# A change to a kernel

A Trainium2 kernel in raw Bass. Each change is traced through the code before it is run; then its result is given, and at the end why.

## The inputs

From the reference program:

~~~python
kernel_name = 'mk_gnn_ffn_d2_gnn_r32_44c3b0'
~~~

The reference program's inputs, by name, type and shape:

~~~text
x: float32 [3125, 256]
src: int32 [53125]
dst: int32 [53125]
edge_attr_64: float32 [53125, 64]
L0_gnn_Wq: float32 [256, 256]
L0_gnn_Wk: float32 [256, 256]
L0_gnn_Wv: float32 [256, 256]
L0_gnn_We: float32 [64, 8]
L0_gnn_Wo: float32 [256, 256]
L0_gnn_bo: float32 [256]
L0_ffn_W1: float32 [256, 1024]
L0_ffn_b1: float32 [1024]
L0_ffn_Wg: float32 [1024, 8]
L0_ffn_bg: float32 [8]
L0_ffn_Wd: float32 [8, 1024, 256]
L0_ffn_bd: float32 [8, 256]
L1_gnn_W1: float32 [256, 256]
L1_gnn_W2: float32 [256, 256]
L1_gnn_b: float32 [256]
L1_ffn_Wr: float32 [256, 8]
L1_ffn_br: float32 [8]
L1_ffn_ln_g: float32 [8, 256]
L1_ffn_ln_b: float32 [8, 256]
L1_ffn_W1: float32 [8, 256, 1024]
L1_ffn_b1: float32 [8, 1024]
L1_ffn_W2: float32 [8, 1024, 256]
L1_ffn_b2: float32 [8, 256]
~~~

## The kernel

This version passes the check below. Parts that the changes do not touch are left out, as marked.

~~~python
from contextlib import ExitStack
import concourse.bass as bass
from concourse import mybir
F32 = mybir.dt.float32
BF16 = mybir.dt.bfloat16
I32 = mybir.dt.int32
ALU = mybir.AluOpType
ACT = mybir.ActivationFunctionType
AX = mybir.AxisListType
N_NODES, D = 3125, 256
N_EDGES, ED = 53125, 64
H, DH = 8, 32
X, C = 8, 1024
P = 125
T = N_NODES // P
G = 5
NG = T // G
# ... lines 18 to 23 stand in the diff
NB1 = (2 * N_NODES + X * (S - 1)) // S
BIG = 1.5e38
MAGIC = 1.5 * 2.0 ** 23
LN_EPS = 1e-5
HALVES = ((0, 112), (112, P))
def previous_use(u, n, per):
    return u - n if u >= n else max(v for v in range(per) if v % n == u % n) - per
class Order:
    def __init__(self, sem):
        self.sem, self.n, self.base = sem, 0, 0
    def link(self, eng, ins):
        ins.then_inc(self.sem, 1)
        self.n += 1
        eng.wait_ge(self.sem, self.base + self.n)
    def turn(self, i, per):
        self.base, self.start, self.per = i * per, self.n, per
    def leave(self, turns):
        assert self.n - self.start == self.per, (self.n - self.start, self.per)
        self.base, self.n = 0, self.start + turns * self.per
def build(nc, x, src, dst, edge_attr_64, L0_gnn_Wq, L0_gnn_Wk, L0_gnn_Wv, L0_gnn_We, L0_gnn_Wo, L0_gnn_bo,
          L0_ffn_W1, L0_ffn_b1, L0_ffn_Wg, L0_ffn_bg, L0_ffn_Wd, L0_ffn_bd, L1_gnn_W1, L1_gnn_W2, L1_gnn_b,
          L1_ffn_Wr, L1_ffn_br, L1_ffn_ln_g, L1_ffn_ln_b, L1_ffn_W1, L1_ffn_b1, L1_ffn_W2, L1_ffn_b2, out):
    top = ExitStack()
    def sb(ctx, name, shape, dt=F32):
        return ctx.enter_context(nc.sbuf_tensor(name, shape, dt))
    def ps(ctx, name, shape, dt=F32):
        return ctx.enter_context(nc.psum_tensor(name, shape, dt))
    def sem(name):
        return top.enter_context(nc.semaphore(name))
    def dram(name, shape, dt=F32):
        return nc.dram_tensor(name, shape, dt, kind="Internal").ap()
    def rows_of_tiles(a):
# ... lines 56 to 62 stand in the diff
        dot_rows = dram("dot_rows", [H, N_EDGES])
        expsum_rows = dram("expsum_rows", [N_EDGES, H])
        f_rows = dram("f_rows", [N_NODES, D])
        run_rows = dram("run_rows", [N_EDGES, D])
        xg0 = dram("xg0", [NB0 * S, D])
        yg0 = dram("yg0", [NB0 * S, D])
        xg1 = dram("xg1", [NB1 * S, D])
        yg1 = dram("yg1", [NB1 * S, D])
        n_sb = sb(top, "n_sb", [P, T, D])
        ident = sb(top, "ident", [128, 128])
        iota_row = sb(top, "iota_row", [P, P])
        before = sb(top, "before", [P, P])
        ones = sb(top, "ones", [128, 128])
        rank8 = sb(top, "rank8", [P, T, X])
        src_i = sb(top, "src_i", [P, J], I32)
        dst_i = sb(top, "dst_i", [P, J], I32)
        dst_f = sb(top, "dst_f", [P, J])
# ... lines 80 to 85 stand in the diff
        src_t = sb(top, "src_t", [P, NK, G], I32)
        base_i = sb(top, "base_i", [1, J], I32)
        logits = sb(top, "logits", [P, T, X])
        gate_b = sb(top, "gate_b", [P, X])
        gate = sb(top, "gate", [P, 2, T])
        slot_i = sb(top, "slot_i", [P, 2, T], I32)
        block_e = sb(top, "block_e", [1, NB1], I32)
        stats = sb(top, "stats", [P, G, 6])
        mean_var = sb(top, "mean_var", [P, G, 2])
        variance = sb(top, "variance", [P, G])
        rstd = sb(top, "rstd", [P, G])
        root_t = sb(top, "root_t", [P, T])
        tile_n = sb(top, "tile_n", [P, G, D])
        exp_par = sb(top, "exp_par", [128, X, KC + 2 * KD])
        b1_0 = sb(top, "b1_0", [128, KC])
        dve_order = Order(sem("dve_order"))
        act_order = Order(sem("act_order"))
        pool_order = Order(sem("pool_order"))
        carrier = sem("carrier")
        def inverse_root(v, y, a, t):
            link = lambda ins: dve_order.link(v, ins)
            link(nc.vector.tensor_scalar(y.bitcast(I32), a.bitcast(I32), 1, None, ALU.logical_shift_right))
            link(nc.vector.tensor_scalar(y.bitcast(I32), y.bitcast(I32), -1.0, float(0x5F3759DF), ALU.mult, ALU.add))
# ... lines 109 to 112 left out
        def normalise(v, src_tile, dst_tile):
            v.sem_inc(carrier, 1)
            for u in range(G):
                last = nc.vector.bn_stats(stats[:, u, :], src_tile(u))
            dve_order.link(v, last)
            v.sem_inc(carrier, 1)
            for u in range(G):
                last = nc.vector.bn_aggr(mean_var[:, u, :], stats[:, u, :])
            dve_order.link(v, last)
            dve_order.link(v, nc.vector.tensor_scalar(variance[:], mean_var[:, :, 1], LN_EPS, None, ALU.add))
            inverse_root(v, rstd[:], variance[:], root_t[:, 0:G])
            for u in range(G):
                last = nc.vector.tensor_scalar(dst_tile(u), src_tile(u), mean_var[:, u, 0:1], rstd[:, u:u + 1],
                                               ALU.subtract, ALU.mult)
# ... lines 127 to 133 left out
        def fetch_turned(tT, psum):
            for b in range(3):
                n = min(4, G * KD - 4 * b)
                last = nc.scalar.activation(tT[:, 4 * b:4 * b + n, :].rearrange("p n c -> p (n c)"),
                                            psum[:, b, 0:n * P], ACT.Copy)
            return last
        sems0 = []
# ... lines 141 to 148 stand in the diff
        s_run, s_runpre, s_rank, s_rankst, s_rankd, s_local, s_localst, s_base = (sem0(n) for n in (
            "runs_counted", "run_prefix_done", "ranks_made", "ranks_stored", "ranks_by_tile", "locals_made", "locals_stored",
            "bases_loaded"))
# ... lines 152 to 161 stand in the diff
            prev_i = sb(st, "prev_i", [P, 1], I32)
            prev_f = sb(st, "prev_f", [P, 1])
            begins = sb(st, "begins", [P, J])
            rank_e = sb(st, "rank_e", [P, J])
            run_pre = sb(st, "run_pre", [P, 1])
            rank_g = sb(st, "rank_g", [NK, G * P])
            base_f = sb(st, "base_f", [NK, G])
            base_g = sb(st, "base_g", [NK, G], I32)
            base_p = sb(st, "base_p", [NK, G])
# ... lines 171 to 175 left out
            OH = 4
            oh_lo = sb(st, "oh_lo0", [P, OH, G, P], BF16)
            oh_hi = sb(st, "oh_hi0", [P, OH, G, T], BF16)
# ... lines 179 to 187 left out
            psQ = ps(st, "psQ0", [128, 2, 512])
# ... lines 189 to 194 left out
            by_tile = lambda a: a[:].rearrange("k (u q) -> k u q", q=P)
# ... lines 196 to 198 left out
            def _(sp):
                dst_p = dst.rearrange("(p j) -> p j", p=P)
                sp.dma_start(dst_i[:], dst_p).then_inc(s_dst, 16)
                sp.wait_ge(s_const, 1)
                sp.dma_start(prev_i[1:P, :], dst_p[0:P - 1, J - 1:J], allow_slow_non_contiguous=True).then_inc(s_dst, 16)
                for i in range(NG):
                    for a, b in HALVES:
                        sp.dma_start(x0[a:b, i * G:(i + 1) * G, :], rows_of_tiles(x)[a:b, i * G:(i + 1) * G, :])\
                          .then_inc(s_xr if i else s_x0, 16)
                    if i == 0:
# ... lines 209 to 215 stand in the diff
                sp.dma_start(rank_g[:], ranks.rearrange("(k e) -> k e", k=NK)).then_inc(s_rankd, 16)
                sp.wait_ge(s_local, 2)
                sp.dma_start(locals_[0:N_EDGES].rearrange("(k e) -> k e", k=NK), local_g[:]).then_inc(s_localst, 16)
                sp.dma_start(locals_[N_EDGES:N_EDGES + G * P].rearrange("(k e) -> k e", k=1), local_g[NK - 1:NK, :])\
                  .then_inc(s_localst, 16)
                sp.dma_start(bases.rearrange("a (k u) -> (a k) u", u=G), base_g[:]).then_inc(s_localst, 16)
                sp.wait_ge(s_localst, 48)
                sp.dma_start(base_i[:], bases).then_inc(s_base, 16)
                with sp.Fori(0, NG) as i:
# ... lines 225 to 234 stand in the diff
                nc.gpsimd.memset(ones[:], 1.0).then_inc(s_const, 1)
                pool_order.link(pool, nc.gpsimd.memset(ident[:], 0.0))
                nc.gpsimd.affine_select(out=ident[:], in_=ident[:], compare_op=ALU.not_equal, fill=1.0, base=0,
                                        pattern=[[-1, 128]], channel_multiplier=1).then_inc(s_const, 1)
                pool_order.link(pool, nc.gpsimd.memset(before[:], 1.0))
                nc.gpsimd.affine_select(out=before[:], in_=before[:], compare_op=ALU.is_gt, fill=0.0, base=0,
                                        pattern=[[1, P]], channel_multiplier=-1).then_inc(s_const, 1)
                nc.gpsimd.iota(iota_row[:], pattern=[[1, P]], base=0, channel_multiplier=0,
# ... lines 243 to 257 stand in the diff
                for n, (a, r) in enumerate(((L1_ffn_b1, "e (c f) -> (e c) f"), (L1_ffn_ln_g, "e (c f) -> (e c) f"),
                                            (L1_ffn_ln_b, "e (c f) -> (e c) f"), (L0_ffn_b1, "(c f) -> c f"))):
                    act.dma_start(par[0:par_rows[n], n, :], a.rearrange(r, f=128)).then_inc(s_par, 16)
                act.wait_ge(s_zero, 1)
                for xg, nb in ((xg0, NB0), (xg1, NB1)):
                    flat = xg.rearrange("(p r) d -> p (r d)", p=128)
# ... lines 264 to 290 stand in the diff
                for n in range(4):
                    last = nc.tensor.transpose(psP[:, par_at[n]:par_at[n] + par_rows[n]], par[0:par_rows[n], n, :],
                                               ident[0:par_rows[n], 0:par_rows[n]])
# ... lines 294 to 300 left out
                pe.sem_inc(s_ohu0, OH)
                pe.wait_ge(s_w0, 48)
                pe.wait_ge(s_rank, 1)
                with pe.Fori(0, NG) as i:
# ... lines 305 to 307 left out
                    for u in range(G):
                        pe.wait_ge(s_qk0e, i * G + previous_use(u, 2, G) + 1 + G)
                        for k in range(KD):
                            last = nc.tensor.matmul(psQ[0:P, u % 2, :], tT[:, u * KD + k, :], w_qkv[:, k, 0:2 * D],
# ... lines 312 to 314 left out
                    for u in range(G):
# ... lines 316 to 320 left out
                        for _ in range(HIST[u]):
                            pe.wait_ge(s_oh0, i * EITER + m + 1)
                            for c in range(G):
                                last = nc.tensor.matmul(psC[0:P, 0:T], oh_lo[:, m % OH, c, :], oh_hi[:, m % OH, c, :],
# ... lines 325 to 333 left out
            def _(v):
                link = lambda ins: dve_order.link(v, ins)
                def norm_group(tiles):
                    normalise(v, lambda u: x0[:, tiles(u), :].rearrange("p a d -> p (a d)"),
# ... lines 338 to 343 stand in the diff
                        nc.vector.tensor_tensor(oh_lo[:, m % OH], iota_row[:].unsqueeze(1).to_broadcast([P, G, P]),
# ... lines 345 to 350 stand in the diff
                nc.vector.tensor_copy(prev_f[:], prev_i[:])
                link(nc.vector.tensor_copy(dst_f[:], dst_i[:]))
                link(nc.vector.tensor_tensor(same[:, 1:J], dst_f[:, 1:J], dst_f[:, 0:J - 1], ALU.is_equal))
# ... lines 354 to 356 left out
                link(nc.vector.tensor_scalar(lo[:], dst_f[:], -float(P // 2), 1.0 / P, ALU.add, ALU.mult))
                link(nc.vector.tensor_scalar(hi[:], lo[:], MAGIC, None, ALU.add))
                link(nc.vector.tensor_scalar(hi[:], hi[:], MAGIC, None, ALU.subtract))
                link(nc.vector.scalar_tensor_tensor(lo[:], hi[:], -float(P), dst_f[:], ALU.mult, ALU.add))
# ... lines 361 to 364 left out
                for n, (a, b) in enumerate(((0, KC), (KC, KC + KD), (KC + KD, KC + 2 * KD))):
                    nc.vector.tensor_copy(exp_par[:, :, a:b], psP[:, par_at[n]:par_at[n] + par_rows[n]]
                                          .rearrange("p (e c) -> p e c", e=X))
# ... lines 368 to 387 stand in the diff
                    norm_group(lambda u: bass.ds((i + 1) * G + u, 1))
                    onehots(i)
                dve_order.leave(NG - 1)
# ... lines 391 to 403 left out
                link(nc.vector.tensor_tensor(pre[:], pre[:], tot[:], ALU.subtract))
                link(nc.vector.tensor_tensor(pre[:], pre[:], psP[0:P, 0:2 * T], ALU.add))
                link(nc.vector.tensor_tensor(idle[:], node_f[:], pre[:, T:2 * T], ALU.subtract))
                link(nc.vector.tensor_scalar(idle[:], idle[:], distinct[:, 0:1], None, ALU.add))
                link(nc.vector.tensor_tensor(pre[:, T:2 * T], pre[:, T:2 * T], idle[:], ALU.subtract))
# ... lines 409 to 413 left out
                link(nc.vector.tensor_copy(end_i[:], pre[:, 0:T]))
        score = sb(top, "score", [P, H, J])
        s_webd, s_ea = sem("we_loaded"), [sem(f"ea{g}_loaded") for g in range(G)]
# ... lines 417 to 437 stand in the diff
            lo = sb(st, "lo", [P, J])
            hi = sb(st, "hi", [P, J])
            src_f = sb(st, "src_f", [P, J])
# ... lines 441 to 446 left out
            psK = ps(st, "psK1", [128, 3, 512])
            block = st.enter_context(nc.Block())
            eav = edge_attr_64.rearrange("(p j) f -> p (j f)", p=P)
            K_SLOT = (0, 1, 0, 1, 2)
            BANKS = ((0, 2), (2, 4), (4, G))
            CH = 112
            CHUNKS = [(a, min(a + CH, J)) for a in range(0, J, CH)]
            turned = qr[:].rearrange("p g u d -> p (g u d)")[:, 0:H * len(CHUNKS) * P]\
# ... lines 455 to 466 stand in the diff
                        for a, b in HALVES:
                            sp.dma_start(ea[a:b, g, :], eav[a:b, bass.ds((i * G * G + g * G) * ED, G * ED)])\
# ... lines 469 to 475 stand in the diff
                    for c, (a, b) in enumerate(CHUNKS):
                        sp.dma_start(dot_rows[heads, a * P:b * P].rearrange("h (t q) -> t h q", q=P),
                                     turned[0:b - a, heads, c, :]).then_inc(s_dst1, 16)
                sp.wait_ge(s_dst1, 2 * 16 * len(CHUNKS))
            @block.gpsimd
            def _(pool):
                with pool.Fori(0, EITER) as i:
                    for g in range(G):
                        pool.wait_ge(s_staged, i * G + g + 1)
                        pool.sem_inc(s_open, 1)
                        for u in range(G):
                            nc.gpsimd.indirect_dma_start(
                                out=qr[:, g, u, :], out_offset=None, in_=q_rows,
                                in_offset=bass.IndirectOffsetOnAxis(ap=src_s[:, g, u:u + 1], axis=0)).then_inc(s_got[g], 16)
# ... lines 490 to 492 left out
            def _(act):
                act.wait_ge(s_webz, 1)
                act.dma_start(we2[0:ED, 0:H], L0_gnn_We).then_inc(s_webd, 16)
                act.dma_start(we2[ED:2 * ED, H:2 * H], L0_gnn_We).then_inc(s_webd, 16)
                act.sem_inc(s_eae, G)
                act.sem_inc(s_esk, G)
# ... lines 499 to 509 stand in the diff
                        act.sem_inc(carrier, 1)
                        stage(bass.ds(i * G + g, 1), g)
                        act.wait_ge(s_ead, i * G + g + 1 + G)
                        nc.scalar.activation(eaT[:, g, 0:2 * P], psE[:, g % 2, 0:2 * P], ACT.Copy)
                        nc.scalar.activation(eaT[0:ED, g, 2 * P:3 * P], psE[0:ED, g % 2, 2 * P:3 * P], ACT.Copy)\
                          .then_inc(s_eae, 1)
                        act.wait_ge(s_es, i * G + g + 1)
                        act.sem_inc(carrier, 1)
                        nc.scalar.activation(score[:, :, bass.ds(i * G * G + g * G, G)].rearrange("p h u -> p u h"),
                                             psS[0:P, g % 2, 0:G * H].rearrange("p (u h) -> p u h", h=H), ACT.Copy)\
                          .then_inc(s_esk, 1)
                for h in range(H):
                    act.wait_ge(s_dT, h + 1)
                    for c, (a, b) in enumerate(CHUNKS):
                        if b - a < CH:
                            nc.scalar.activation(turned[0:CH, h, 0:c, :].rearrange("t c q -> t (c q)"),
                                                 psK[0:CH, h % 3, 0:c * P], ACT.Copy)
                            last = nc.scalar.activation(turned[0:b - a, h, c, :], psK[0:b - a, h % 3, c * P:(c + 1) * P], ACT.Copy)
                    last.then_inc(s_dk, 1)
            @block.tensor
            def _(pe):
                pe.wait_ge(s_cntz, 1)
                pe.wait_ge(s_webd, 32)
# ... lines 533 to 543 stand in the diff
                            w = min(128, G * ED - n * 128)
# ... lines 545 to 550 stand in the diff
                            w = min(128, G * ED - n * 128)
                            last = nc.tensor.matmul(psS[0:P, g % 2, n * 2 * H:n * 2 * H + w // ED * H],
# ... lines 553 to 570 stand in the diff
                                                    skip_group_check=True)
                        last.then_inc(s_ohu, 1)
                nc.tensor.matmul(psC[0:P, 0:T], zb[:], zb[:, 0:T], start=False, stop=True,
                                 skip_group_check=True).then_inc(s_cnt, 1)
                pe.wait_ge(s_free, G + NK)
                for h in range(H):
                    if h >= 3:
                        pe.wait_ge(s_dk, h - 2)
                    for c, (a, b) in enumerate(CHUNKS):
                        last = nc.tensor.transpose(psK[0:b - a, h % 3, c * P:(c + 1) * P], dots[:, h, a:b], ident[0:P, 0:P])
                    last.then_inc(s_dT, 1)
            @block.vector
# ... lines 583 to 594 stand in the diff
                dve_order.link(v, nc.vector.tensor_scalar(hi[:], hi[:], MAGIC, None, ALU.subtract))
                dve_order.link(v, nc.vector.scalar_tensor_tensor(lo[:], hi[:], -float(P), src_f[:], ALU.mult, ALU.add))
# ... lines 597 to 610 stand in the diff
                        at = bass.ds(i * G * G + g * G, G)
                        k_onehots((g + 1) % G, K_SLOT[(g + 1) % G], i + (g + 1) // G)
                        v.wait_ge(s_ohu, i * G + g + 1)
                        nc.vector.tensor_tensor(oh_lo[:, g], iota_row[:].unsqueeze(1).to_broadcast([P, G, P]),
                                                lo[:, at].unsqueeze(2).to_broadcast([P, G, P]), ALU.is_equal)
                        nc.vector.tensor_tensor(oh_hi[:, g], iota_row[:, 0:T].unsqueeze(1).to_broadcast([P, G, T]),
                                                hi[:, at].unsqueeze(2).to_broadcast([P, G, T]), ALU.is_equal).then_inc(s_oh, 1)
                        v.wait_ge(s_got[g], G * 16 * (i + 1))
                        for m, (a, b) in enumerate(BANKS):
                            v.wait_ge(s_kx, (i * G + g) * 3 + m + 1)
                            nc.vector.tensor_tensor(qr[:, g, a:b].rearrange("p u d -> p (u d)"),
                                                    qr[:, g, a:b].rearrange("p u d -> p (u d)"),
                                                    psK[0:P, m, 0:(b - a) * D], ALU.mult).then_inc(s_kfree, 1)
                        v.wait_ge(s_kfree, (i * G + g) * 3 + 6)
                        v.sem_inc(carrier, 1)
# ... lines 626 to 628 left out
                dve_order.link(v, nc.vector.tensor_copy(counts[:, 0, :], psC[0:P, 0:T]))
        for s in sems0:
            nc.release_semaphore(s)
        x_sb = sb(top, "x_sb", [P, T, D])
        carry_on = sb(top, "carry_on", [P, T, P])
        attn = sb(top, "attn", [P, T, H])
        s_next, s_rows, s_cont = sem("next_loaded"), sem("heads_tails"), sem("carry_on_made")
        s_rowsT, s_rowsK, s_lr, s_lrT = (sem(n) for n in ("rows_turned", "rows_kept", "reach_made", "reach_turned"))
        s_dot, s_xback, s_targets, s_m, s_ex, s_sums, s_sumst, s_den, s_over = (sem(n) for n in (
            "dots_loaded", "x_back", "targets_ready", "shifted", "exp_done", "sums_ready", "sums_stored", "sums_gathered", "over_done"))
        with ExitStack() as st:
# ... lines 640 to 646 left out
            first = sb(st, "first", [P, 2, J])
# ... lines 648 to 662 left out
            def _(sp):
                for a, b in HALVES:
# ... lines 665 to 668 left out
                for a, b in HALVES:
                    sp.dma_start(x_sb[a:b], rows_of_tiles(x)[a:b]).then_inc(s_xback, 16)
                sp.wait_ge(s_sums, 1)
                for a, b in HALVES:
# ... lines 673 to 676 left out
            def _(pool):
                nc.gpsimd.iota(carry_on[:], pattern=[[P, T], [1, P]], base=0, channel_multiplier=0,
                               allow_small_or_imprecise_dtypes=True).then_inc(s_targets, 1)
                pool.wait_ge(s_sumst, 32)
                for t in range(T):
                    nc.gpsimd.indirect_dma_start(out=den[:, t, :], out_offset=None, in_=expsum_rows,
                                                 in_offset=bass.IndirectOffsetOnAxis(ap=end_i[:, t:t + 1], axis=0))\
# ... lines 684 to 705 left out
            def _(v):
                link = lambda ins: dve_order.link(v, ins)
# ... lines 708 to 712 left out
                for n, c in ((0, 0), (1, J - 1)):
                    last = nc.vector.tensor_scalar(first[:, n, :], dst_f[:], dst_f[:, c:c + 1], None, ALU.is_equal)
                link(last)
                link(nc.vector.tensor_scalar(first[:], first[:], -1.0, BIG, ALU.add, ALU.mult))
# ... lines 717 to 732 left out
                nc.vector.tensor_tensor(gap[:, 0, 1:P], row[:, LAST, 1:P], row[:, LAST, 0:P - 1], ALU.is_equal)
                nc.vector.tensor_tensor(gap[:, 1, 0:P - 1], row[:, FIRST, 0:P - 1], row[:, FIRST, 1:P], ALU.is_equal)
                link(nc.vector.tensor_tensor(gap[:, 2, 1:P], row[:, FIRST, 1:P], row[:, LAST, 0:P - 1], ALU.is_equal))
# ... lines 736 to 748 left out
                nc.vector.tensor_tensor(rmax[:], score[:], rmax[:], ALU.subtract).then_inc(s_m, 1)
# ... lines 750 to 756 left out
                nc.vector.tensor_scalar(carry_on[:], carry_on[:], key[:, 1:2], None, ALU.is_equal).then_inc(s_cont, 1)
# ... lines 758 to 768 left out
        s_w3, s_agg, s_trA, s_tA, s_trB, s_tB, s_o3, s_n3, s_kept3, s_h3, s_ge3, s_lg3, s_lg3e = (sem(n) for n in (
# ... lines 770 to 772 left out
        with ExitStack() as st:
# ... lines 774 to 787 left out
            def _(sp):
# ... lines 789 to 792 left out
                sp.dma_start(gate_b[:], L0_ffn_bg.partition_broadcast(P)).then_inc(s_w3, 16)
# ... lines 794 to 825 left out
            def _(act):
# ... lines 827 to 842 left out
                def keep_logits(i):
                    act.wait_ge(s_lg3, i + 1)
                    act.sem_inc(carrier, 1)
# ... lines 846 to 896 left out
        def route(name, picks, n_blocks, xg):
            s_pick, s_cum, s_slot, s_block, s_scat = (sem(name + n) for n in (
                "_picked", "_counted", "_slots", "_blocks", "_scattered"))
            with ExitStack() as st:
# ... lines 901 to 917 left out
                s_iota = sem(name + "_iota")
                @block.gpsimd
                def _(pool):
                    nc.gpsimd.iota(step[:], pattern=[[0, X], [S, T]], base=0, channel_multiplier=0,
                                   allow_small_or_imprecise_dtypes=True).then_inc(s_iota, 1)
                    nc.gpsimd.iota(b_of[:], pattern=[[1, n_blocks], [0, X]], base=0, channel_multiplier=0,
                                   allow_small_or_imprecise_dtypes=True).then_inc(s_iota, 1)
                    pool.wait_ge(s_slot, 1)
                    for k in range(picks):
                        for t in range(T):
                            nc.gpsimd.indirect_dma_start(out=xg, out_offset=bass.IndirectOffsetOnAxis(
                                ap=slot_i[:, k, t:t + 1], axis=0), in_=n_sb[:, t, :], in_offset=None).then_inc(s_scat, 16)
# ... lines 930 to 941 left out
                def _(v):
# ... lines 943 to 947 left out
                    nc.vector.tensor_tensor(work[:], logits[:], over_e(0), ALU.subtract).then_inc(s_pick, 1)
# ... lines 949 to 992 left out
        def experts(name, n_blocks, xg, yg, W1, W2, b2, own_w1):
            s_w1c, s_x0 = sem(name + "_common_w1"), [sem(f"{name}_rows{n}") for n in range(2)]
            s_w1 = [sem(f"{name}_w1_{n}_loaded") for n in range(2)] if own_w1 else None
            s_w2 = [sem(f"{name}_w2_{n}_loaded") for n in range(2)]
            s_tr, s_xT, s_h, s_ge, s_y, s_ye, s_yfree, s_yst = (sem(name + n) for n in (
# ... lines 998 to 1000 left out
            with ExitStack() as st:
# ... lines 1002 to 1016 left out
                def _(sp):
# ... lines 1018 to 1021 left out
                    def load_rows_and_w1(b, s, at):
                        sp.wait_ge(s_tr, b + 1)
                        sp.dma_start(xr[s][:], xg[bass.ds(b * S, S), :]).then_inc(s_x0[s], 16)
# ... lines 1025 to 1044 left out
                def _(pool):
                    pool.sem_inc(s_yfree, 2)
                    with pool.Fori(0, turns) as t:
                        for s in range(2):
                            pool.wait_ge(s_ye, t * 2 + s + 1 + 2)
                            pool.sem_inc(carrier, 1)
# ... lines 1051 to 1065 left out
                def _(pe):
                    def turn(t, s):
                        pe.wait_ge(s_x0[s], (t + 1) * 16)
# ... lines 1069 to 1111 left out
                def _(v):
                    def fetch_rows(t, s, order):
                        b = t * 2 + s
                        if own_w1:
                            e = v.value_load(block_e[0:1, order], min_val=0, max_val=X - 1)
                            v.wait_ge(s_ge, b + 1)
                            v.sem_inc(carrier, 1)
# ... lines 1119 to 1148 left out
        s_y0, s_f6, s_f6st = sem("y0_gathered"), sem("f6_ready"), sem("f6_stored")
        with ExitStack() as st:
# ... lines 1151 to 1153 left out
            def _(pool):
                for t in range(T):
                    nc.gpsimd.indirect_dma_start(out=yt[:, t, :], out_offset=None, in_=yg0,
                                                 in_offset=bass.IndirectOffsetOnAxis(ap=slot_i[:, 0, t:t + 1], axis=0))\
# ... lines 1158 to 1174 left out
            def _(sp):
                with sp.Fori(0, NG) as i:
                    sp.wait_ge(s_f6, i + 1)
                    sp.dma_start(rows_of_tiles(f_rows)[:, bass.ds(i * G, G), :], yt[:, bass.ds(i * G, G), :]).then_inc(s_f6st, 16)
                sp.wait_ge(s_f6st, 16 * NG)
        s_st7, s_open7, s_free7, s_acc, s_accst, s_accfree, s_a0 = (sem(n) for n in (
            "indices7_staged", "gathers7_open", "rows7_free", "sums7_ready", "sums7_stored", "sums7_free", "sums7_zeroed"))
        s_got7 = [sem(f"rows7_{g}_gathered") for g in range(G)]
        acc_ctx = ExitStack()
        acc = sb(acc_ctx, "acc7", [P, G, G, D])
        with ExitStack() as st:
# ... lines 1186 to 1189 left out
            def _(act):
                with act.Fori(0, EITER) as i:
                    for g in range(G):
                        act.wait_ge(s_free7, i * G + g + 1)
                        act.sem_inc(carrier, 1)
                        nc.scalar.activation(src_s[:, g, :], src_i[:, bass.ds(i * G * G + g * G, G)], ACT.Copy).then_inc(s_st7, 1)
            @block.gpsimd
            def _(pool):
                with pool.Fori(0, EITER) as i:
                    for g in range(G):
                        pool.wait_ge(s_st7, i * G + g + 1)
                        pool.sem_inc(s_open7, 1)
                        for u in range(G):
                            nc.gpsimd.indirect_dma_start(out=fr[:, g, u, :], out_offset=None, in_=f_rows,
                                                         in_offset=bass.IndirectOffsetOnAxis(ap=src_s[:, g, u:u + 1], axis=0))\
# ... lines 1205 to 1241 left out
        s_w8, s_b8, s_gr, s_bd, s_g8, s_tr8, s_t8, s_e8, s_ef, s_n8, s_tr8n, s_t8n, s_lg8, s_lg8e, s_cs = (sem(n) for n in (
            "w8_loaded", "bias8_loaded", "sums8_gathered", "joined8", "g8_ready", "sums8_turned", "sums8T_ready", "e8_done",
            "e8_fetched", "n8_ready", "n8_turned", "n8T_ready", "logits8_done", "logits8_kept", "carry_staged"))
        s_br = sem("router_bias_loaded")
        with ExitStack() as st:
# ... lines 1247 to 1266 left out
            def _(sp):
# ... lines 1268 to 1270 left out
                sp.dma_start(bn[:], L1_gnn_b.partition_broadcast(P)).then_inc(s_b8, 16)
                sp.dma_start(gate_b[:], L1_ffn_br.partition_broadcast(P)).then_inc(s_br, 16)
# ... lines 1273 to 1276 left out
            def _(pool):
                for t in range(T):
                    nc.gpsimd.indirect_dma_start(out=gr[:, t, :], out_offset=None, in_=run_rows,
                                                 in_offset=bass.IndirectOffsetOnAxis(ap=end_i[:, t:t + 1], axis=0))\
# ... lines 1281 to 1335 left out
            def _(act):
# ... lines 1337 to 1340 left out
                def keep_logits(i):
# ... lines 1342 to 1344 left out
                    act.sem_inc(carrier, 1)
# ... lines 1346 to 1392 left out
        s_y1, s_o11, s_out = [sem(f"y1_{n}_gathered") for n in range(2)], sem("o11_ready"), sem("out_stored")
        with ExitStack() as st:
# ... lines 1395 to 1397 left out
            def _(pool):
                for k in range(2):
                    for t in range(T):
                        nc.gpsimd.indirect_dma_start(out=yt[:, k, t, :], out_offset=None, in_=yg1,
                                                     in_offset=bass.IndirectOffsetOnAxis(ap=slot_i[:, k, t:t + 1], axis=0))\
# ... lines 1403 to 1416 left out
            def _(sp):
                with sp.Fori(0, NG) as i:
                    sp.wait_ge(s_o11, NG + i + 1)
                    sp.dma_start(rows_of_tiles(out)[:, bass.ds(i * G, G), :], x_sb[:, bass.ds(i * G, G), :]).then_inc(s_out, 16)
# ... lines 1421 to 1439 left out
~~~

## The check

Each version is built for the chip and then run in the instruction-level simulator with its race detector on. The run must end, and the outputs must be finite and agree with the reference within bounds. A version can fail by a data race, a semaphore race, a deadlock, NaN or inf, wrong values, a read of memory that it has not written, or a refusal by the build. The simulator fills memory that was never written with NaN and refuses most reads of bytes that still belong to an earlier tile.

## Change 1, to the kernel above

~~~diff
--- before.py
+++ after.py
@@ -18,6 +18,9 @@
 J = N_EDGES // P
 EITER = J // (G * G)
 NK = J // G
+R = 42
+CB = -(-(R - 1 + P) // R)
+KB = -(-N_NODES // R) + CB - 1
 KD, KC = D // 128, C // 128
 S = 128
 NB0 = (N_NODES + X * (S - 1)) // S
@@ -56,7 +59,7 @@
         return a.rearrange("(t p) d -> p t d", p=P)
     with top:
         q_rows = dram("q_rows", [N_NODES, D])
-        k_rows = dram("k_rows", [N_NODES, D])
+        k_rows = dram("k_rows", [KB * R, 3 * D], BF16)
         ranks = dram("ranks", [N_EDGES])
         locals_ = dram("locals_", [N_EDGES + G * P], BF16)
         bases = dram("bases", [1, J], I32)
@@ -80,6 +83,7 @@
         same = sb(top, "same", [P, J])
         counts = sb(top, "counts", [P, 2, T])
         node_f = sb(top, "node_f", [P, T])
+        rank_p = sb(top, "rank_p", [3 * R, CB])
         has_in = sb(top, "has_in", [P, T])
         rsq_deg = sb(top, "rsq_deg", [P, T])
         end_i = sb(top, "end_i", [P, T], I32)
@@ -141,8 +145,8 @@
         def sem0(name):
             sems0.append(nc.alloc_semaphore(name=name))
             return sems0[-1]
-        s_dst, s_src, s_x0, s_xr, s_w0, s_par, s_zero, s_fill = (sem0(n) for n in (
-            "dst_loaded", "src_loaded", "x0_loaded", "x_rest_loaded", "qkv_w_loaded", "par_loaded", "zeros_made", "slots_filled"))
+        s_dst, s_src, s_srcp, s_x0, s_xr, s_w0, s_par, s_zero, s_fill = (sem0(n) for n in (
+            "dst_loaded", "src_loaded", "src_by_partition", "x0_loaded", "x_rest_loaded", "qkv_w_loaded", "par_loaded", "zeros_made", "slots_filled"))
         s_const, s_par_turned, s_par_kept = sem0("consts_made"), sem0("par_turned"), sem0("par_kept")
         s_n0, s_tr0, s_t0, s_qk0, s_v0 = (sem0(n) for n in ("n0_ready", "tr0_done", "t0_ready", "qk0_done", "v0_done"))
         s_qk0e, s_v0e, s_qst = sem0("qk0_fetched"), sem0("v0_fetched"), sem0("q_stored")
@@ -152,10 +156,14 @@
         s_srcf, s_srcT, s_oh0, s_ohu0, s_cnt0, s_deg, s_degpre, s_pos, s_kst = (sem0(n) for n in (
             "src_float", "src_turned", "dst_onehots_made", "dst_onehots_used", "in_counts_done", "in_degrees", "degree_prefix_done",
             "k_places", "k_stored"))
+        s_khi, s_krem, s_kmid, s_klo, s_tail = (sem0(n) for n in ("k_hi", "k_rest", "k_mid", "k_lo", "tail_zeroed"))
         with ExitStack() as st:
             x0 = sb(st, "x0", [P, T, D])
             w_qkv = sb(st, "w_qkv", [128, KD, 3 * D])
-            qk = sb(st, "qk", [P, T, 2 * D])
+            q_sb = sb(st, "q_sb", [P, T, D])
+            k_f = sb(st, "k_f", [P, G, D])
+            k_r = sb(st, "k_r", [P, G, D])
+            k3 = sb(st, "k3", [P, T, 3, D], BF16)
             tT = sb(st, "tT0", [128, G * KD, P])
             zeros = sb(st, "zeros", [128, 2048])
             par = sb(st, "par", [X * KC, 4, 128])
@@ -209,7 +217,7 @@
                         sp.dma_start(src_g[:], src.rearrange("(k e) -> k e", k=NK)).then_inc(s_src, 16)
                         for n, w in enumerate((L0_gnn_Wq, L0_gnn_Wk, L0_gnn_Wv)):
                             sp.dma_start(w_qkv[:, :, n * D:(n + 1) * D], w.rearrange("(k p) d -> p k d", p=128)).then_inc(s_w0, 16)
-                sp.dma_start(src_i[:], src.rearrange("(p j) -> p j", p=P)).then_inc(s_src, 16)
+                sp.dma_start(src_i[:], src.rearrange("(p j) -> p j", p=P)).then_inc(s_srcp, 16)
                 sp.wait_ge(s_rank, 1)
                 sp.dma_start(ranks.rearrange("(p j) -> p j", p=P), rank_e[:]).then_inc(s_rankst, 16)
                 sp.wait_ge(s_rankst, 16)
@@ -225,10 +233,10 @@
                     sp.wait_ge(s_qk0e, (i + 1) * G + G)
                     for a, b in HALVES:
                         sp.dma_start(rows_of_tiles(q_rows)[a:b, bass.ds(i * G, G), :],
-                                     qk[a:b, bass.ds(i * G, G), 0:D]).then_inc(s_qst, 16)
+                                     q_sb[a:b, bass.ds(i * G, G), :]).then_inc(s_qst, 16)
                 sp.wait_ge(s_qst, 32 * NG)
                 sp.wait_ge(s_base, 16)
-                sp.wait_ge(s_src, 32)
+                sp.wait_ge(s_srcp, 16)
             @block.gpsimd
             def _(pool):
                 nc.gpsimd.memset(prev_i[:], -1).then_inc(s_const, 1)
@@ -243,15 +251,17 @@
                                allow_small_or_imprecise_dtypes=True).then_inc(s_const, 1)
                 nc.gpsimd.iota(node_f[:], pattern=[[P, T]], base=0, channel_multiplier=1,
                                allow_small_or_imprecise_dtypes=True).then_inc(s_const, 1)
+                nc.gpsimd.iota(rank_p[:], pattern=[[R, CB]], base=0, channel_multiplier=1,
+                               allow_small_or_imprecise_dtypes=True).then_inc(s_const, 1)
                 nc.gpsimd.memset(zb[:], 0.0).then_inc(s_const, 1)
                 nc.gpsimd.memset(zeros[:], 0.0).then_inc(s_zero, 1)
                 nc.gpsimd.iota(rank8[:], pattern=[[0, T], [-1, X]], base=X, channel_multiplier=0,
                                allow_small_or_imprecise_dtypes=True).then_inc(s_const, 1)
                 pool.wait_ge(s_pos, 1)
-                pool.wait_ge(s_qk0e, NG * G + G)
+                pool.wait_ge(s_klo, NG)
                 for t in range(T):
                     nc.gpsimd.indirect_dma_start(out=k_rows, out_offset=bass.IndirectOffsetOnAxis(ap=pos_i[:, t:t + 1], axis=0),
-                                                 in_=qk[:, t, D:2 * D], in_offset=None).then_inc(s_kst, 16)
+                                                 in_=k3[:, t].rearrange("p c d -> p (c d)"), in_offset=None).then_inc(s_kst, 16)
                 pool.wait_ge(s_kst, 16 * T)
             @block.scalar
             def _(act):
@@ -264,27 +274,37 @@
                     for at in range(0, nb * D, 2048):
                         n = min(2048, nb * D - at)
                         act.dma_start(flat[:, at:at + n], zeros[:, 0:n]).then_inc(s_fill, 16)
+                for a in range(N_NODES, KB * R, 128):
+                    n = min(128, KB * R - a)
+                    act.dma_start(k_rows[a:a + n, :], zeros[0:n, 0:3 * D // 2].bitcast(BF16)).then_inc(s_tail, 16)
                 act.sem_inc(s_qk0e, G)
                 act.sem_inc(s_v0e, 1)
                 with act.Fori(0, NG) as i:
                     act.wait_ge(s_tr0, i + 1)
                     fetch_turned(tT, psT).then_inc(s_t0, 1)
+                    act.wait_ge(s_krem, i)
                     for u in range(G):
                         act.wait_ge(s_qk0, i * G + u + 1)
                         act.sem_inc(carrier, 1)
-                        nc.scalar.activation(qk[:, bass.ds(i * G + u, 1), 0:D].rearrange("p a d -> p (a d)"),
+                        nc.scalar.activation(q_sb[:, bass.ds(i * G + u, 1), :].rearrange("p a d -> p (a d)"),
                                              psQ[0:P, u % 2, 0:D], ACT.Copy, scale=DH ** -0.5)
-                        nc.scalar.activation(qk[:, bass.ds(i * G + u, 1), D:2 * D].rearrange("p a d -> p (a d)"),
-                                             psQ[0:P, u % 2, D:2 * D], ACT.Copy).then_inc(s_qk0e, 1)
+                        nc.scalar.activation(k_f[:, u, :], psQ[0:P, u % 2, D:2 * D], ACT.Copy).then_inc(s_qk0e, 1)
+                    act.wait_ge(s_qk0e, (i + 1) * G + G)
+                    act.sem_inc(carrier, 1)
+                    nc.scalar.activation(k3[:, bass.ds(i * G, G), 0, :], k_f[:], ACT.Copy).then_inc(s_khi, 1)
                     for u in range(G):
                         act.wait_ge(s_v0, i * G + u + 1)
                         act.sem_inc(carrier, 1)
                         nc.scalar.activation(n_sb[:, bass.ds(i * G + u, 1), :].rearrange("p a d -> p (a d)"),
                                              psV[0:P, 0:D], ACT.Copy).then_inc(s_v0e, 1)
+                    act.wait_ge(s_krem, i + 1)
+                    act.sem_inc(carrier, 1)
+                    nc.scalar.activation(k3[:, bass.ds(i * G, G), 1, :], k_r[:], ACT.Copy).then_inc(s_kmid, 1)
+                act.wait_ge(s_tail, 16 * -(-(KB * R - N_NODES) // 128))
                 act.wait_ge(s_fill, 16 * (-(-NB0 * D // 2048) - (-NB1 * D // 2048)))
             @block.tensor
             def _(pe):
-                pe.wait_ge(s_const, 8)
+                pe.wait_ge(s_const, 9)
                 pe.wait_ge(s_run, 1)
                 nc.tensor.matmul(psV[0:P, 0:1], before[:], rank_e[:, J - 1:J], start=True, stop=True).then_inc(s_runpre, 1)
                 pe.wait_ge(s_par, 64)
@@ -338,6 +358,11 @@
                               lambda u: tile_n[:, u, :]).then_inc(s_n0, 1)
                 def onehots(i):
                     for m in range(EITER):
+                        if m == OH:
+                            v.wait_ge(s_khi, i + 1)
+                            v.sem_inc(carrier, 1)
+                            nc.vector.tensor_tensor(k_r[:], k_f[:], k3[:, bass.ds(i * G, G), 0, :], ALU.subtract)\
+                              .then_inc(s_krem, 1)
                         at = bass.ds((i * EITER + m) * G, G)
                         v.wait_ge(s_ohu0, i * EITER + previous_use(m, OH, EITER) + 1 + OH)
                         v.sem_inc(carrier, 1)
@@ -345,6 +370,11 @@
                                                 lo[:, at].unsqueeze(2).to_broadcast([P, G, P]), ALU.is_equal)
                         nc.vector.tensor_tensor(oh_hi[:, m % OH], iota_row[:, 0:T].unsqueeze(1).to_broadcast([P, G, T]),
                                                 hi[:, at].unsqueeze(2).to_broadcast([P, G, T]), ALU.is_equal).then_inc(s_oh0, 1)
+                    v.wait_ge(s_kmid, i + 1)
+                    v.wait_ge(s_krem, i + 1)
+                    v.sem_inc(carrier, 1)
+                    nc.vector.tensor_tensor(k3[:, bass.ds(i * G, G), 2, :], k_r[:], k3[:, bass.ds(i * G, G), 1, :], ALU.subtract)\
+                      .then_inc(s_klo, 1)
                 v.wait_ge(s_dst, 32)
                 nc.vector.memset(same[:, 0:1], 0.0)
                 nc.vector.memset(one_row[:], 1.0)
@@ -368,20 +398,20 @@
                 nc.vector.tensor_copy(b1_0[:], psP[:, par_at[3]:par_at[3] + KC]).then_inc(s_par_kept, 1)
                 v.wait_ge(s_x0, 32)
                 norm_group(lambda u: slice(u, u + 1))
-                v.wait_ge(s_src, 32)
+                v.wait_ge(s_src, 16)
                 nc.vector.tensor_copy(src_gf[:], src_g[:]).then_inc(s_srcf, 1)
                 v.wait_ge(s_rankd, 16)
-                link(nc.vector.tensor_scalar(base_f[:], by_tile(rank_g)[:, :, 0], -float(P // 2), 1.0 / P, ALU.add, ALU.mult))
+                link(nc.vector.tensor_scalar(base_f[:], by_tile(rank_g)[:, :, 0], -(R - 1) / 2, 1.0 / R, ALU.add, ALU.mult))
                 link(nc.vector.tensor_scalar(base_f[:], base_f[:], MAGIC, None, ALU.add))
                 link(nc.vector.tensor_scalar(base_f[:], base_f[:], MAGIC, None, ALU.subtract))
                 nc.vector.tensor_copy(base_g[:], base_f[:]).then_inc(s_local, 1)
-                link(nc.vector.tensor_scalar(base_p[:], base_f[:], float(P), None, ALU.mult))
+                link(nc.vector.tensor_scalar(base_p[:], base_f[:], float(R), None, ALU.mult))
                 nc.vector.tensor_tensor(by_tile(local_g), by_tile(rank_g), base_p[:].unsqueeze(2).to_broadcast([NK, G, P]),
                                         ALU.subtract).then_inc(s_local, 1)
                 v.wait_ge(s_srcT, 1)
                 nc.vector.tensor_copy(src_t[:], psP[0:P, 0:J].rearrange("p (u k) -> p k u", u=G))
                 v.wait_ge(s_xr, 32 * (NG - 1))
-                v.wait_ge(s_const, 8)
+                v.wait_ge(s_const, 9)
                 with v.Fori(0, NG - 1) as i:
                     dve_order.turn(i, 14)
                     v.wait_ge(s_tr0, i + 1)
@@ -417,21 +447,22 @@
         s_staged, s_open = sem("indices_staged"), sem("gathers_open")
         s_got = [sem(f"rows{g}_gathered") for g in range(G)]
         s_loc = [sem(f"locals{g}_loaded") for g in range(G)]
-        s_kf = [sem(f"k{n}_loaded") for n in range(2)]
+        s_kp = sem("k_parts_loaded")
         s_free, s_ead, s_eae, s_es, s_esk = (sem(n) for n in ("rows_free", "ea_turned", "ea_fetched", "edge_score_done",
                                                        "edge_score_kept"))
         s_oh, s_ohu, s_cnt, s_webz, s_cntz = (sem(n) for n in ("onehots_made", "onehots_used", "counts_done", "we_zeroed",
                                                        "zero_lhs"))
-        s_khi, s_krem, s_kmid, s_klo, s_kt, s_kx, s_kfree, s_dT, s_dk, s_dst1 = (sem(n) for n in (
-            "k_hi", "k_rest", "k_mid", "k_lo", "k_onehots", "k_expanded", "k_banks_free", "dots_turned", "dots_kept", "dots_stored"))
+        s_kt, s_kx, s_kfree, s_dT, s_dk, s_dst1 = (sem(n) for n in (
+            "k_onehots", "k_expanded", "k_banks_free", "dots_turned", "dots_kept", "dots_stored"))
         with ExitStack() as st:
             we2 = sb(st, "we2", [2 * ED, 2 * H])
             src_s = sb(st, "src_s", [P, G, G], I32)
             qr = sb(st, "qr", [P, G, G, D])
-            kf = sb(st, "kf", [P, 2, G, D])
-            kp = sb(st, "kp", [P, T + 1, 3, D], BF16)
-            loc = sb(st, "loc", [P, G, G * P], BF16)
-            oh_k = sb(st, "oh_k", [P, 3, 2, G * P], BF16)
+            kp = sb(st, "kp", [3 * R, KB, D], BF16)
+            loc = sb(st, "loc", [3 * R, G, G * P], BF16)
+            k_at = sb(st, "k_at", [3 * R, CB])
+            part_of = sb(st, "part_of", [3 * R, 2])
+            oh_k = sb(st, "oh_k", [3 * R, 3, CB, G * P], BF16)
             ea = sb(st, "ea", [P, G, G * ED])
             eaT = sb(st, "eaT", [128, G, 3 * P])
             dots = sb(st, "dots", [P, H, J])
@@ -455,12 +486,10 @@
                           .rearrange("p (h c q) -> p h c q", h=H, c=len(CHUNKS))
             @block.sync
             def _(sp):
-                sp.dma_start(loc[:, 0, :], locals_[0:G * P].partition_broadcast(P)).then_inc(s_loc[0], 16)
-                for i in range(NG):
-                    if i >= 2:
-                        sp.wait_ge(s_klo, i)
-                    for a, b in HALVES:
-                        sp.dma_start(kf[a:b, i % 2], rows_of_tiles(k_rows)[a:b, i * G:(i + 1) * G, :]).then_inc(s_kf[i % 2], 16)
+                sp.dma_start(loc[:, 0, :], locals_[0:G * P].partition_broadcast(3 * R)).then_inc(s_loc[0], 16)
+                for c in range(3):
+                    sp.dma_start(kp[c * R:(c + 1) * R], k_rows[:, c * D:(c + 1) * D].rearrange("(b r) d -> r b d", r=R))\
+                      .then_inc(s_kp, 16)
                 with sp.Fori(0, EITER) as i:
                     for g in range(G):
                         sp.wait_ge(s_ead, i * G + g + 1)
@@ -469,7 +498,7 @@
                               .then_inc(s_ea[g], 16)
                         sp.wait_ge(s_kt, i * G + g + 2)
                         sp.dma_start(loc[:, (g + 1) % G, :], locals_[bass.ds((i * G + g + 1) * G * P, G * P)]
-                                     .partition_broadcast(P)).then_inc(s_loc[(g + 1) % G], 16)
+                                     .partition_broadcast(3 * R)).then_inc(s_loc[(g + 1) % G], 16)
                 for part in range(2):
                     heads = slice(part * H // 2, (part + 1) * H // 2)
                     sp.wait_ge(s_dk, (part + 1) * H // 2)
@@ -499,11 +528,6 @@
                 def stage(at, g):
                     nc.scalar.activation(src_s[:, g, :], src_t[:, at, :].rearrange("p a u -> p (a u)"), ACT.Copy)\
                       .then_inc(s_staged, 1)
-                for i in range(NG):
-                    act.wait_ge(s_kf[i % 2], 32 * (i // 2 + 1))
-                    nc.scalar.activation(kp[:, i * G:(i + 1) * G, 0, :], kf[:, i % 2], ACT.Copy).then_inc(s_khi, 1)
-                    act.wait_ge(s_krem, i + 1)
-                    nc.scalar.activation(kp[:, i * G:(i + 1) * G, 1, :], kf[:, i % 2], ACT.Copy).then_inc(s_kmid, 1)
                 with act.Fori(0, EITER) as i:
                     for g in range(G):
                         act.wait_ge(s_free, i * G + g + 1)
@@ -533,11 +557,11 @@
                 nc.tensor.matmul(psC[0:P, 0:T], zb[:], zb[:, 0:T], start=True, stop=False, skip_group_check=True)
                 pe.sem_inc(s_ead, G)
                 pe.sem_inc(s_ohu, G)
-                pe.wait_ge(s_klo, NG + 1)
+                pe.wait_ge(s_kp, 48)
                 with pe.Fori(0, EITER) as i:
                     for g in range(G):
-                        first = [pe.value_load(base_i[0:1, bass.ds(i * G * G + g * G + u, 1)], min_val=0, max_val=T - 1)
-                                 for u in range(G)]
+                        _, first = nc.values_load_multi_w_load_instructions(
+                            base_i[0:1, bass.ds(i * G * G + g * G, G)], engines=[mybir.EngineType.PE], min_val=0, max_val=KB - CB)
                         pe.wait_ge(s_ea[g], 32 * (i + 1))
                         pe.wait_ge(s_eae, i * G + previous_use(g, 2, G) + 1 + G)
                         for n in range(3):
@@ -545,6 +569,16 @@
                             last = nc.tensor.transpose(psE[0:w, g % 2, n * P:(n + 1) * P], ea[:, g, n * 128:n * 128 + w],
                                                        ident[0:P, 0:P])
                         last.then_inc(s_ead, 1)
+                        pe.wait_ge(s_kt, i * G + g + 1 + G)
+                        for m, (a, b) in enumerate(BANKS):
+                            pe.wait_ge(s_kfree, (i * G + g) * 3 + m + 1)
+                            for u in range(a, b):
+                                for c in range(CB):
+                                    last = nc.tensor.matmul(psK[0:P, m, (u - a) * D:(u - a + 1) * D],
+                                                            oh_k[:, K_SLOT[g], c, u * P:(u + 1) * P],
+                                                            kp[:, bass.ds(first[u] + c, 1), :].rearrange("p a d -> p (a d)"),
+                                                            start=(c == 0), stop=(c == CB - 1))
+                            last.then_inc(s_kx, 1)
                         pe.wait_ge(s_eae, i * G + g + 1 + G)
                         pe.wait_ge(s_esk, i * G + previous_use(g, 2, G) + 1 + G)
                         for n in range(3):
@@ -553,18 +587,6 @@
                                                     eaT[0:w, g, n * P:(n + 1) * P], we2[0:w, 0:w // ED * H],
                                                     start=True, stop=True)
                         last.then_inc(s_es, 1)
-                        pe.wait_ge(s_kt, i * G + g + 1 + G)
-                        for m, (a, b) in enumerate(BANKS):
-                            pe.wait_ge(s_kfree, (i * G + g) * 3 + m + 1)
-                            for u in range(a, b):
-                                for c in range(2):
-                                    for part in range(3):
-                                        last = nc.tensor.matmul(
-                                            psK[0:P, m, (u - a) * D:(u - a + 1) * D],
-                                            oh_k[:, K_SLOT[g], c, u * P:(u + 1) * P],
-                                            kp[:, bass.ds(first[u] + c, 1), part, :].rearrange("p a d -> p (a d)"),
-                                            start=(c == 0 and part == 0), stop=(c == 1 and part == 2))
-                            last.then_inc(s_kx, 1)
                         pe.wait_ge(s_oh, i * G + g + 1)
                         for u in range(G):
                             last = nc.tensor.matmul(psC[0:P, 0:T], oh_lo[:, g, u, :], oh_hi[:, g, u, :], start=False, stop=False,
@@ -583,12 +605,16 @@
             def _(v):
                 def k_onehots(slot, k_slot, turn):
                     v.wait_ge(s_loc[slot], 16 * (turn + 1))
-                    for c in range(2):
-                        last = nc.vector.tensor_scalar(oh_k[:, k_slot, c, :], loc[:, slot, :], node_f[:, c:c + 1], None, ALU.is_equal)
+                    for c in range(CB):
+                        last = nc.vector.tensor_scalar(oh_k[:, k_slot, c, :], loc[:, slot, :], k_at[:, c:c + 1], None, ALU.is_equal)
                     last.then_inc(s_kt, 1)
                 nc.vector.memset(we2[:], 0.0).then_inc(s_webz, 1)
                 nc.vector.memset(zb[:], 0.0).then_inc(s_cntz, 1)
-                nc.vector.memset(kp[:, T], 0.0).then_inc(s_klo, 1)
+                for n in range(2):
+                    last = nc.vector.tensor_scalar(part_of[:, n:n + 1], rank_p[:, 0:1], float((n + 1) * R), -float(R), ALU.is_ge, ALU.mult)
+                dve_order.link(v, last)
+                for n in range(2):
+                    dve_order.link(v, nc.vector.tensor_scalar(k_at[:], rank_p[:] if n == 0 else k_at[:], part_of[:, n:n + 1], None, ALU.add))
                 dve_order.link(v, nc.vector.tensor_copy(src_f[:], src_i[:]))
                 dve_order.link(v, nc.vector.tensor_scalar(lo[:], src_f[:], -float(P // 2), 1.0 / P, ALU.add, ALU.mult))
                 dve_order.link(v, nc.vector.tensor_scalar(hi[:], lo[:], MAGIC, None, ALU.add))
@@ -597,14 +623,6 @@
                 v.sem_inc(s_free, G)
                 v.sem_inc(s_kt, G)
                 v.sem_inc(s_kfree, 3)
-                for i in range(NG):
-                    v.wait_ge(s_khi, i + 1)
-                    nc.vector.tensor_tensor(kf[:, i % 2], kf[:, i % 2], kp[:, i * G:(i + 1) * G, 0, :], ALU.subtract)\
-                      .then_inc(s_krem, 1)
-                    v.wait_ge(s_kmid, i + 1)
-                    v.wait_ge(s_krem, i + 1)
-                    nc.vector.tensor_tensor(kp[:, i * G:(i + 1) * G, 2, :], kf[:, i % 2], kp[:, i * G:(i + 1) * G, 1, :], ALU.subtract)\
-                      .then_inc(s_klo, 1)
                 k_onehots(0, K_SLOT[0], 0)
                 with v.Fori(0, EITER) as i:
                     for g in range(G):
~~~

### Trace

1. The diff in order.
- Constants: R=42, CB=ceil(166/42)=4, KB=75+3=78, so KB·R=3276.
- `k_rows` becomes [3276, 768] bf16. `rank_p` [126,4] is new.
- Semaphores `s_srcp`, `s_khi`, `s_krem`, `s_kmid`, `s_klo`, `s_tail` join `sems0`.
- `qk` becomes `q_sb`, `k_f`, `k_r`, `k3`.
- SP: `src_i` counts on `s_srcp`, and the q store reads `q_sb`.
- Pool: one more iota, a wait on `s_klo`, a scatter of `k3`.
- ACT: tail zeroing, k split copies. PE: `s_const` 9.
- DVE: subtractions in `onehots`, `s_src` 16, base division by R.
- Second block: `kf` goes; `kp`, `loc`, `oh_k` have 126 partitions; `k_at` and `part_of` are new; three loads use `s_kp`; the split loop is gone; base loads are batched; k matmuls move before the score matmuls, four per tile instead of six.

2. Constants and iotas. Pool increments now run prev_i 1, ones 2, ident 3, before 4, iota_row 5, node_f 6, rank_p 7, zb 8, rank8 9. The printed full waits on PE and DVE are 9. Waits of 1 keep their meaning. Closed.

3. Space, first block: `qk` freed 51200 B per partition; 25600+5120+5120+38400=74240 comes in, net +23040. The top tensors come to about 46.5 KB. This block has x0 25600, w_qkv 6144, the four new tensors 74240, tT 5000, zeros 8192, par 2048, one-hots 6000, and about 17 KB of smaller ones. The total is near 191 KB, over 20 KB below the about 208 KiB of usable space that the Trainium skill's SBUF page gives. In the second block `kp` is 78·512=39936 B, exactly the old 26·3·512; `kf` frees 10240 and `oh_k` grows by 7500. That block shrinks.

4. Is every byte of `k_rows` written before the loads? The scatter writes 768 bf16 from `k3[:, t]` for 3125 positions; the old code read all 3125 rows after the same `pos_i` scatter. The tail is 151 rows: n=128 at 3125, n=23 at 3253, from `zeros[0:n, 0:384].bitcast(BF16)`, 768 wide, after `act.wait_ge(s_zero, 1)`. The wait value is 16·2=32, two DMAs. The tail and scatter rows are disjoint. Pool's `s_kst` 400 and ACT's `s_tail` 32 end the writes before the next block.

5. `src_i`: could DVE read `src_g` early with `s_src` 16? Only the `src_g` load now increments `s_src`. `src_i` is first read by `src_f` in the next block, and SP ends with `sp.wait_ge(s_srcp, 16)`. The split makes each wait unambiguous.

6. The k split, group 0. ACT passes `wait_ge(s_krem, 0)`, writes k_f[0..4], waits `s_qk0e` 10 (5 seeded), copies part 0, `s_khi`=1. DVE at m=4 waits 1, writes `k_r`, `s_krem`=1. ACT after the V copies waits 1, copies part 1, `s_kmid`=1. DVE after m=16 waits `s_kmid` 1 and its own `s_krem` 1, writes part 2, `s_klo`=1. Group 2: ACT waits `s_krem` 2 before overwriting `k_f`, so DVE's read of group 1 is over, and that read itself followed `s_khi` 2. Group 4 ends with `s_klo`=5, pool's wait. Parts 0 and 1 are covered through DVE's waits.

7. `k_r` reuse: group i+1 overwrites it at m=4. ACT's read is covered by `s_kmid`. DVE's own read in the `s_klo` instruction is earlier on the same engine, with eight one-hot instructions between; the Trainium skill's PSUM page calls the VectorE queue strict FIFO, and this is a read before a later write, not the read-after-write that its VectorE page warns of. The read-after-write case has its `s_krem` wait.

8. Can the first block deadlock? DVE stops at m=4 for `s_khi` i+1. This needs PE's q/k matmuls of group i, which stand before that group's histogram matmuls, and the histogram of i-1, whose 17 one-hots are already issued. ACT needs `s_krem` i, given in the preceding `onehots`. At the end DVE waits for `s_kmid`, which needs all V matmuls; those stand among histogram matmuls whose one-hots have all been made. Next group's transposes need the `n0` made by `norm_group(i+1)`, issued before `onehots(i)`. No cycle. `dve_order` still has 14 links a turn, since the additions call no `link`. The call for the last group is among omitted lines.

9. Bases: (r-20.5)/42 rounded. r=0 gives -0.488→0; r=41 gives 0.488→0; r=42 gives 0.512→1; r=3124 gives 73.9→74. KB-CB=74, and 74+3=77 is the last block of 78. Ranks rise at most 1 per edge, so local ≤41+124=165<168, exact in bf16.

10. `k_at`: p≥42 gives -42 and p≥84 another -42, so k_at[p,c]=p mod 42+42c. p=0:0; p=83:41; p=125:41; each plus 42c. `part_of` is linked, and each `k_at` write is linked. `rank_p` was written in the first block. Both tensors start at partition 0.

11. `kp`: part c goes to partitions 42c..42c+41 as [42,78,256] on both sides. PE waits 48=3·16 before the first matmul. One matmul with K=126 adds hi+mid+lo of one block; four blocks cover locals 0..167. Output is 125×256 fp32, two per 2 KiB bank. Each tile's four matmuls finish before the next start flag; by the Trainium skill's PSUM page that flag clears bits, not the finished tile's data.

12. `oh_k` reuse after the move. In group g DVE writes the slot of g+1, last read in g-1 at nearest. DVE waited for all three `s_kx` values of g-1 before its multiplies, so those matmuls are done. `loc` slots keep their `s_kt` wait: idx+2 with 5 seeded covers the one-hots five back.

13. Does putting k first deadlock? PE k(idx) needs `s_kt` idx+6, made in DVE group idx-1, and `s_kfree` from multiplies idx-1, which need gathers idx-1, staged by ACT before it waits on `s_es` idx-1. ACT's stage(idx) precedes its wait for `s_es` idx. DVE makes `s_oh` before waiting for `s_kx`. For idx 0 the seeds 5 and 3, with the `k_onehots` call before the loop, suffice. No ring. `psE`, `psS` and `psK` keep their waits.

14. `values_load_multi_w_load_instructions` takes a [1,5] int32 slice and is unpacked as a pair; its use of `first[u]` matches five values with bounds 0..74. The base bytes were loaded and waited for in the first block. The printed lines show no conflict.

15. Weighing: no fault was found. The riskiest new access is the overwrite of `k_f` and `k_r` each group, closed by `act.wait_ge(s_krem, i)` and `v.wait_ge(s_kmid, i + 1)`; next is the `oh_k` rewrite, closed by the `s_kx` waits. What remains open is the batched load helper. The forecast is a pass.

Verdict before the run: it passes the check (chance of passing: 85 in 100).

### Result

The version failed with a data race.

~~~text
RaceCondition: Single-core race (core 0)
WRITE(k_r) without proper synchronization with prior op READ(k_r) which is DVE instruction #305, but this WRITE is only synchronized with DVE instructions through #304.
Prior Instruction I-1063 : DVE TensorTensor out=[dt.bfloat16@k3_set:R[DVE_tmp_1074][[19200, 125], [768, 5], [1, 256]]] in=[dt.float32@k_r_set:[[1280, 125], [1, 1280]], dt.bfloat16@k3_set:R[DVE_tmp_1068][[19200, 125], [768, 5], [1, 256]]] op=AluOpType.subtract  update:S[k_lo]++1
Current Instruction I-1096 : DVE TensorTensor out=[dt.float32@k_r_set:[[1280, 125], [1, 1280]]] in=[dt.float32@k_f_set:[[1280, 125], [1, 1280]], dt.bfloat16@k3_set+15360:[[19200, 125], [768, 5], [1, 256]]] op=AluOpType.subtract  update:S[k_rest]++1
~~~

## Why change 1 failed

Another version passed the same check. Against the failing version (the hunks that bear on the fault; 2 others are left out):

~~~diff
--- before.py
+++ after.py
@@ -258,7 +258,7 @@
                 nc.gpsimd.iota(rank8[:], pattern=[[0, T], [-1, X]], base=X, channel_multiplier=0,
                                allow_small_or_imprecise_dtypes=True).then_inc(s_const, 1)
                 pool.wait_ge(s_pos, 1)
-                pool.wait_ge(s_klo, NG)
+                pool.wait_ge(s_klo, NG + 1)
                 for t in range(T):
                     nc.gpsimd.indirect_dma_start(out=k_rows, out_offset=bass.IndirectOffsetOnAxis(ap=pos_i[:, t:t + 1], axis=0),
                                                  in_=k3[:, t].rearrange("p c d -> p (c d)"), in_offset=None).then_inc(s_kst, 16)
@@ -360,6 +360,7 @@
                     for m in range(EITER):
                         if m == OH:
                             v.wait_ge(s_khi, i + 1)
+                            v.wait_ge(s_klo, i + 1)
                             v.sem_inc(carrier, 1)
                             nc.vector.tensor_tensor(k_r[:], k_f[:], k3[:, bass.ds(i * G, G), 0, :], ALU.subtract)\
                               .then_inc(s_krem, 1)
@@ -371,10 +372,12 @@
                         nc.vector.tensor_tensor(oh_hi[:, m % OH], iota_row[:, 0:T].unsqueeze(1).to_broadcast([P, G, T]),
                                                 hi[:, at].unsqueeze(2).to_broadcast([P, G, T]), ALU.is_equal).then_inc(s_oh0, 1)
                     v.wait_ge(s_kmid, i + 1)
-                    v.wait_ge(s_krem, i + 1)
+                    v.wait_ge(s_krem, i + 2)
                     v.sem_inc(carrier, 1)
                     nc.vector.tensor_tensor(k3[:, bass.ds(i * G, G), 2, :], k_r[:], k3[:, bass.ds(i * G, G), 1, :], ALU.subtract)\
                       .then_inc(s_klo, 1)
+                v.sem_inc(s_krem, 1)
+                v.sem_inc(s_klo, 1)
                 v.wait_ge(s_dst, 32)
                 nc.vector.memset(same[:, 0:1], 0.0)
                 nc.vector.memset(one_row[:], 1.0)
~~~

The message names two VectorE instructions: the `.then_inc(s_klo, 1)` subtraction, which reads `k_r`, and the later `.then_inc(s_krem, 1)` subtraction, which overwrites it. The second one's `k3_set+15360` is 20 tiles of 768 elements, so it belongs to group 4, after `dve_order.leave(NG - 1)`. The reader is group 3's.

Inside the loop, the links of `norm_group` make DVE wait on later DVE completions between the two. After the loop nothing does. Group 4's waits at m=0 to 3 reach back at most to group 3's one-hot 16, likely #304. Instruction #305 follows it. The waits on `s_khi` and `s_kmid` do not cover #305 either.

The checker's rule, taken from the message, is that between two VectorE instructions an overwrite needs a wait or an explicit drain covering the earlier read even on the same engine. The repair adds `v.wait_ge(s_klo, i + 1)`, seeded by `v.sem_inc(s_klo, 1)`, and moves Pool's wait to `NG + 1`. Group 4 then waits for 5: the seed plus four reads. This is a real ordering. The `s_krem` shifts only match that semaphore's seed.

A chip is probably unharmed. The PSUM page calls this queue strict FIFO, the VectorE page says the next op normally waits for the pipe to empty, and eight one-hot instructions stand between. No chip run shows it.

On a chip. Only the checker objects to this; by the code and the pages no harm to the result on a chip follows (not run).

The trace in hindsight. Step 7 found the exact pair and closed it wrongly: "this is a read before a later write". It took the strict FIFO of the PSUM page as enough for a checker that counts waits. It assumed this without asking which wait covers the `s_klo` instruction.

The printed code gave only a hint: `onehots` has `v.wait_ge(s_krem, i + 1)` for a same-engine dependence, but that one is a read-after-write, which step 7 set apart. The `s_ohu0` waits before the one-hot rewrites cover TensorE's reads, so they say nothing about a same-engine rewrite.

The step also reasoned about a general group i+1. Running the last trip shows the difference. Groups 1 to 3 have `norm_group` links before their `k_r` write, while group 4 has only four `s_ohu0` waits and the `s_khi` wait. With `previous_use(0, 4, 17)` equal to -1, the m=0 wait stops at one-hot 16 of group 3, just before the `k_r` read.

Step 6 asked only about the `k_f` read and the read-after-write on `k_r`. Step 15 carried the error on, naming `s_kmid` as the closing wait for `k_r`, though it covers only ACT's read. The recounted bases, tail rows and space growth hold.

To carry over. When a change adds a single-buffered scratch tile read and rewritten by the same VectorE in raw code, name the wait that covers the last read before each rewrite. Do so separately for the trip peeled off after the loop, because links in the loop body may be what covered the others.
